# A change to a kernel

A Trainium2 kernel in raw Bass. Each change is traced through the code before it is run; then its result is given, and at the end why.

## The inputs

From the reference program:

~~~python
kernel_name = 'mk_lm_tower_d1_tok_ids1024_r4_3a3f6a'
~~~

The reference program's inputs, by name, type and shape:

~~~text
x: int32 [4, 512]
L0_tok_W: float32 [50257, 256]
L0_attn_Wq: float32 [256, 256]
L0_attn_bq: float32 [256]
L0_attn_Wk: float32 [256, 256]
L0_attn_bk: float32 [256]
L0_attn_Wv: float32 [256, 256]
L0_attn_bv: float32 [256]
L0_attn_Wo: float32 [256, 256]
L0_attn_bo: float32 [256]
L0_ffn_W_qkv: float32 [256, 768]
L0_ffn_b_qkv: float32 [768]
L0_ffn_W_gate: float32 [256, 8]
L0_ffn_b_gate: float32 [8]
L0_ffn_W_experts: float32 [8, 256, 256]
L0_ffn_b_experts: float32 [8, 256]
~~~

## The kernel

This version passes the check below. Parts that the changes do not touch are left out, as marked.

~~~python
from contextlib import ExitStack
import numpy as np
import concourse.bass as bass
from concourse import mybir
F32 = mybir.dt.float32
BF16 = mybir.dt.bfloat16
I32 = mybir.dt.int32
U32 = mybir.dt.uint32
ALU = mybir.AluOpType
ACT = mybir.ActivationFunctionType
AX = mybir.AxisListType
P = 128
B = 4
T = 512
NT = T // P
D = 256
NC = D // P
H = 16
HD = D // H
G = 4
GH = H // G
E = 8
TOP_K = 2
PARTS = 3
PRODUCTS = (((0, 1), (0, 2)), ((1, 0), (1, 1)), ((0, 0), (2, 0)))
THIRDS = len(PRODUCTS)
NB = 2 * THIRDS
SHIFT_ROW = NB * HD
KROWS = SHIFT_ROW + 2
VW = 32
VSTRIDE = 20
VCOLS = (H - 1) * VSTRIDE + VW
UNITS = G * NT
EPS = 1e-5
NEG = -1.0e38
SCALE = float(HD) ** -0.5
TWO_ONES = float(np.array([0x3F803F80], np.uint32).view(np.float32)[0])
LOCAL, FULL = 0, 1
LEAD = (7, 6)
TILES = (2, 4)
MAXIMA = (3, 4)
BANKS = (2, 4)
PV_LAG = (2, 1)
WARM, WARM_X = 6, 17
START_STACK, START_SHIFT = 15, 23
START_HEADS = {21: (0, 1), 22: (2, 3), 23: (4,), 24: (5,), 25: (6,)}
STAGES = ((LOCAL, 0), (LOCAL, 1), (LOCAL, 2), (FULL, 0), (LOCAL, 3), (FULL, 1), (FULL, 2), (FULL, 3))
LAST = len(STAGES) - 1
STAGE = {kb: s for s, kb in enumerate(STAGES)}
START = -1
PREPS = {
    START: (("local", 1, 11), ("local", 0, 0)),
    0: (("local", 1, -16), ("local", 2, 1)),
    1: (("out", 0, 0), ("full", 0, 9)),
    2: (("full", 0, -23), ("out", 1, 0), ("local", 3, 9)),
    3: (("out", 2, 0), ("full", 1, 9)),
    4: (("full", 1, -23), ("full", 2, 1), ("route", 0, 28), ("dense", 2, 32)),
    5: (("route", 0, -4), ("dense", 2, 0), ("out", 3, 0), ("full", 3, 9), ("experts", 0, 36)),
    6: (("full", 3, -23), ("experts", 0, 4), ("dense", 3, 29)),
    7: (("experts", 0, -28), ("dense", 3, -3), ("combine", 0, 2), ("combine", 1, 10)),
}
START_SLOTS, VS_ONES = 27, 5
HALF_SLOTS = 2 * UNITS
X_STEP = (6, 7)
Q_STEPS = {"first": (9, 10, 11, 12), "later": (9, 11, 13, 15)}
V_STEPS = {"first": (13, 14), "second": (14, 16), LOCAL: (10, 12), FULL: (8, 8, 9, 10)}
GATE_STEP, COMB_STEP, EB_STEP = 10, 22, (25, 27)
SPLIT_STEP = 20
BIAS_PRODUCTS = ((0, 0), (0, 1), (0, 2), (1, 0), (1, 1), (2, 0))
AO_STEP, WO_STEP = (2, 6), (8, 9)
GATE_STEPS, DENSE_GATE_STEPS = 16, 12
READ_LATER = ("q", "ex", "dx", "o", "eb", "route")
SPARSE = 2
PAIR_TILES = SPARSE * NT
EXPERT_TILES = 2 * PAIR_TILES + E
TILE_JOBS = EXPERT_TILES // 2
BLOCKS = 2 * NT * 2
ROUTE_STEPS = 13
SCATTER_STEP = 4
DENSE_JOBS = 2 * E
W_RING, X_RING, Y_RING = 5, 3, 2
LOAD_STEP, W_STEP, DENSE_W_STEP, STORE_STEP, ADD_STEP = -5, -3, -4, 4, 6
EX_BEFORE = {2: 0, 0: DENSE_JOBS, 3: DENSE_JOBS + TILE_JOBS}
W_BEFORE = {2: 0, 0: E, 3: E + EXPERT_TILES}
def at(b, per_batch, k):
    return b * per_batch + k
def summed_before(per_stage):
    return [sum(per_stage[STAGES[i][0]] for i in range(s)) for s in range(len(STAGES) + 1)]
ROWS_BEFORE = summed_before([H * n for n in TILES])
MAXIMA_BEFORE = summed_before([H * n for n in MAXIMA])
SCORES_BEFORE = summed_before([UNITS * n for n in BANKS])
V_BEFORE = summed_before([len(V_STEPS[kind]) for kind in (LOCAL, FULL)])
MASKS_BEFORE = summed_before([UNITS, 0])
def window_columns(w):
    if w < 2:
        return (0, P) if w == 0 else (P, 3 * P)
    return (w % 2) * 2 * P, (w % 2 + 1) * 2 * P
def maxima_up_to(s, k):
    return MAXIMA_BEFORE[s] + (k + 1 if STAGES[s][0] == FULL else k + 1 + k // 2 + 1)
def maxima_up_to_row(r):
    s = next(i for i in range(len(STAGES)) if ROWS_BEFORE[i] <= r < ROWS_BEFORE[i + 1])
    return maxima_up_to(s, r - ROWS_BEFORE[s])
def rows_beside(s, u):
    kind = STAGES[s][0]
    head = u + LEAD[kind]
    if head < H:
        return [(s, TILES[kind] * head + i) for i in range(TILES[kind])]
    if s == LAST:
        return []
    after = STAGES[s + 1][0]
    first, end = (-(-TILES[after] * LEAD[after] * (head - H + j) // LEAD[kind]) for j in (0, 1))
    return [(s + 1, k) for k in range(first, end)]
def gate_step_no(b, k):
    return GATE_STEPS * min(b, SPARSE) + DENSE_GATE_STEPS * max(b - SPARSE, 0) + k
def last_bank(n):
    if n < W_BEFORE[0]:
        return 2 * n + 1
    if n < W_BEFORE[3]:
        return EX_BEFORE[0] + (n - W_BEFORE[0]) // 2
    return EX_BEFORE[3] + 2 * (n - W_BEFORE[3]) + 1
def begun(s, t):
    per = BANKS[STAGES[s][0]]
    return SCORES_BEFORE[s] + per * (t // 2) + per // 2 * (t % 2) + 1
def first_rows(t):
    return [(0, TILES[LOCAL] * head + i) for head in START_HEADS.get(t, ()) for i in range(TILES[LOCAL])]
def units_times_v(s, u):
    units = []
    if u == 0 and s > 0:
        units.append((s - 1, UNITS - 1))
    if PV_LAG[STAGES[s][0]] <= u < UNITS:
        units.append((s, u - PV_LAG[STAGES[s][0]]))
    return units
def shift_turned(s, u):
    if u % 4 == 2 and (u < 12 or s < LAST):
        return G * s + u // 4 + 1
    return None
def shift_half(s, u):
    return 1 if u == 14 and FULL in (STAGES[s][0], STAGES[min(s + 1, LAST)][0]) else STAGES[s][0]
def output_turned(s, u):
    kind = STAGES[s][0]
    if u == 1 and s > 0:
        return G * s - 1
    if u % 4 == 2 - kind and u > 4:
        return G * s + u // 4 - 1
    return None
def q_step(p):
    return Q_STEPS["first" if p == 0 else "later"]
def v_step(p):
    return V_STEPS[("first", "second")[p] if p < 2 else STAGES[p][0]]
def prep_jobs(what, b, step):
    jobs = []
    if what in ("local", "full"):
        p = STAGE[(LOCAL, FULL)[what == "full"], b]
        jobs += [("x", p, c) for c in range(NC) if step == X_STEP[c]]
        jobs += [("q", p, i) for i in range(4) if step == q_step(p)[i]]
        jobs += [("v", p, j) for j, first in enumerate(v_step(p)) if step == first]
        if what == "full" and step == COMB_STEP:
            jobs.append(("comb", b, 0))
        if what == "full":
            jobs += [("eb", b, j) for j in range(2) if step == EB_STEP[j]]
    if what == "out":
        jobs += [("ao", b, c) for c in range(NC) if step == AO_STEP[c]]
        jobs += [("wo", b, j) for j in range(2) if step == WO_STEP[j]]
    if what == "route" and step == 0:
        jobs.append(("route", b, 0))
    if what == "experts":
        jobs += [(name, b, i) for name, first in (("xs", 0), ("ex", 2)) for i in range(TILE_JOBS)
                 if step == first + 2 * i]
    if what == "dense":
        jobs += [("dx", b, i) for i in range(DENSE_JOBS) if step == 2 * i]
    return jobs
def half_slot_jobs(s, t):
    if s > START and t < 0:
        s, t = s - 1, (START_SLOTS if s == 0 else HALF_SLOTS) + t
    jobs = [("shift", 0, 0)] if s == START and t == START_SHIFT else []
    if s > START:
        if t % 2 == shift_half(s, t // 2) and shift_turned(s, t // 2) is not None:
            jobs.append(("shift", shift_turned(s, t // 2), 0))
        if t % 2 == 1 and output_turned(s, t // 2) is not None:
            jobs.append(("o", output_turned(s, t // 2), 0))
    for what, b, first in PREPS[s]:
        jobs += prep_jobs(what, b, t - first)
    return [job for job in jobs if job[0] not in READ_LATER] + [job for job in jobs if job[0] in READ_LATER]
def all_jobs():
    jobs = []
    for s in range(START, len(STAGES)):
        jobs += [job for t in range(START_SLOTS if s == START else HALF_SLOTS) for job in half_slot_jobs(s, t)]
    return jobs + [("o", G * len(STAGES) - 1, 0)]
JOBS = all_jobs()
JOB = {job: n for n, job in enumerate(JOBS)}
def tower(nc, x, tok_w, wq, bq, wk, bk, wv, bv, wo, bo, wqkv, bqkv, wg, bg, wexp, bexp, out):
    with ExitStack() as ctx:
        def sb(name, shape, dt=F32):
            return ctx.enter_context(nc.sbuf_tensor(name, shape, dt))
        def sem(name):
            return ctx.enter_context(nc.semaphore(name))
        ids = sb("ids", [P, B * NT], I32)
        h = sb("h", [P, B * NT, D])
        xn_local = sb("xn_local", [P, NT, D])
        xn_full = [sb(f"xn_full{k}", [P, NT, D]) for k in (0, 1)]
        xT_local = sb("xT_local", [P, NC, T])
        xT_full = [sb(f"xT_full{k}", [P, NC, T]) for k in (0, 1)]
        AOT = xT_local
        w_q = sb("w_q", [P, NC, D])
        w_k = sb("w_k", [P, NC, D])
        w_v = sb("w_v", [P, NC, D])
        w_o = sb("w_o", [P, NC, D])
        w_qkv = sb("w_qkv", [P, NC, 3 * D + E])
        w_exp = [w_q, w_k, w_v] + [sb(f"w_exp{k}", [P, NC, D]) for k in range(W_RING - 3)]
        xs = [sb(f"xs{k}", [P, 2, D]) for k in range(X_RING)]
        exp_bias, bias_rest = (xs[k][0:E, 0, :] for k in (1, 2))
        bias_parts = xs[0][0:E, :, :].bitcast(BF16).rearrange("e j n -> e (j n)")[:, 0:PARTS * D]\
            .rearrange("e (a n) -> e a n", a=PARTS)
        xsT = [sb(f"xsT{k}", [P, 2 * NC * P]) for k in (0, 1)]
        ys = [sb(f"ys{k}", [P, 2, D]) for k in range(Y_RING)]
        qk_bias = [sb(f"qk_bias{k}", [P, 2, NC]) for k in (0, 1)]
        v_bias = [sb(f"v_bias{k}", [P, D]) for k in (0, 1)]
        o_bias = sb("o_bias", [P, D])
        gate_bias = sb("gate_bias", [P, E])
        parts = sb("parts", [P, 4, PARTS, T], BF16)
        rest = sb("rest", [P, 2, T])
        QS = [sb(f"QS{k}", [P, H, T], BF16) for k in (0, 1)]
        KS = [sb(f"KS{k}", [P, H, T], BF16) for k in (0, 1)]
        VS = [sb(f"VS{k}", [P, NT, VCOLS]) for k in range(3)]
        prob = sb("prob", [P, 2, GH, T])
        prob_local = prob[:, :, :, :].rearrange("p s i (a w) -> p s a i w", a=2)
        OT = sb("OT", [P, T])
        AO = sb("AO", [P, NT, D])
        AF = AO
        y = [buffer[:, k, :].rearrange("p (k d) -> p k d", k=TOP_K) for buffer in (xT_local, rest)
             for k in (0, 1)] + xs
        neg_max = [sb(f"neg_max{k}", [P, NT, H]) for k in (0, 1)]
        shift = sb("shift", [P, 2, GH, NT], BF16)
        shiftT = sb("shiftT", [2 * GH * NT, P], BF16)
        rden = sb("rden", [P, NT, GH])
        ident = sb("ident", [P, P])
        ident_bf = sb("ident_bf", [P, P], BF16)
        mask_q = sb("mask_q", [P, P], BF16)
        stats = sb("stats", [P, NT, 6])
        mean = sb("mean", [P, NT])
        var = sb("var", [P, NT])
        apart = sb("apart", [P, NT])
        rstd = sb("rstd", [P, NT])
        var_eps = sb("var_eps", [P, NT])
        minus_half = sb("minus_half", [P, NT])
        eps = sb("eps", [P, NT])
        first_exp = sb("first_exp", [P, NT])
        logit = sb("logit", [P, NT, E])
        neg_top = sb("neg_top", [P, NT])
        gexp = sb("gexp", [P, NT, E])
        gden = sb("gden", [P, NT])
        grec = sb("grec", [P, NT])
        above = sb("above", [P, NT, E, E])
        equal = sb("equal", [P, NT, E, E])
        comb_parts = sb("comb_parts", [P, NT, len(BIAS_PRODUCTS), E], BF16)
        comb_rest = sb("comb_rest", [P, NT, E])
        combT = sb("combT", [len(BIAS_PRODUCTS) * E, T], BF16)
        bias_stack = sb("bias_stack", [len(BIAS_PRODUCTS) * E, D], BF16)
        before = sb("before", [P, E, E])
        rank = sb("rank", [P, NT, E])
        chosen = sb("chosen", [P, NT, E])
        comb = [sb(f"comb{k}", [P, NT, E]) for k in (0, 1)]
        sel = sb("sel", [P, PAIR_TILES, E], BF16)
        pick = sb("pick", [P, PAIR_TILES, TOP_K, E])
        picked = sb("picked", [P, PAIR_TILES, TOP_K, E])
        weight = sb("weight", [P, PAIR_TILES, TOP_K])
        tri = sb("tri", [P, P], BF16)
# ... lines 268 to 285 left out
        SC = [ctx.enter_context(nc.psum_tensor(f"SC{i}", [P, T], F32)) for i in (0, 1)]
        ST = [ctx.enter_context(nc.psum_tensor(f"ST{i}", [P, T], F32)) for i in range(3)]
        OB = ctx.enter_context(nc.psum_tensor("OB", [P, T], F32))
        R = [ctx.enter_context(nc.psum_tensor(f"R{i}", [P, T], F32)) for i in (0, 1)]
        x_sorted = nc.dram_tensor("x_sorted", [EXPERT_TILES * P, D], F32).ap()
        y_sorted = nc.dram_tensor("y_sorted", [EXPERT_TILES * P, D], F32).ap()
        scratch = [nc.dram_tensor(f"scratch{s}", [4, HD, PARTS, 8, T], BF16).ap() for s in range(len(STAGES))]
# ... lines 293 to 367 left out
        QK_LOADS, OTHER_LOADS = 9, 10
        STACK_PIECES = 2 * THIRDS
        STACK_LOADS = 16 * STACK_PIECES
        STACK_SLOT = 2
        block = ctx.enter_context(nc.Block())
        def bank_of(job):
            return R[JOB[job] % 2]
        def xT_of(p):
            kind, b = STAGES[p]
            return xT_local if kind == LOCAL else xT_full[b % 2]
        def xn_of(p):
            kind, b = STAGES[p]
            return xn_local if kind == LOCAL or b >= SPARSE else xn_full[b]
        def dense_no(b, e):
            return at(b - SPARSE, E, e)
        def shift_row(s, g, j):
            row = QS[s % 2][SHIFT_ROW + j:SHIFT_ROW + j + 1, g * GH:(g + 1) * GH, :]
            return row.rearrange("o i (t c) -> o (i t) c", c=P)
        def ring_count(n, ring):
            return 16 * (n // ring + 1)
        def stack(queue, p, m, third, of_k, written, groups=(0, 2)):
# ... lines 389 to 394 left out
            part = scratch[p][2 * m + of_k][:, :, n, :].rearrange("r a n t -> r a (n t)")
            first, second = (product[of_k] for product in PRODUCTS[third])
            src = part[:, first:second + 1:second - first] if first < second else \
                part[:, first:first + 1].to_broadcast([HD, 2, part.shape[-1]])
            queue.dma_start((QS, KS)[of_k][p % 2][third:SHIFT_ROW:THIRDS, heads, :].rearrange("r n t -> r (n t)"), src)\
                .then_inc(s_stacked[p % 2][m] if p > 0 else s_first[2 * m + groups[0]], 16)
        @block.sync
        def _(sp):
# ... lines 403 to 422 left out
            def write_parts(p, m):
                for i in (2 * m, 2 * m + 1):
                    for a, s_part in enumerate((s_part1, s_part2, s_part3)):
                        sp.wait_ge(s_part, at(p, 4, i + 1))
                        sp.dma_start(scratch[p][i, :, a].rearrange("r n t -> n r t"), parts[:, i, a, :])\
                            .then_inc(s_written[m], 16)
            def shift_rows(group):
                s, g = group // G, group % G
                sp.wait_ge(s_shT, group + 1)
                for j in range(2):
                    sp.dma_start(shift_row(s, g, j), shiftT[j * GH * NT:(j + 1) * GH * NT, :]).then_inc(s_shrow, 16)
            out_v = out.rearrange("b (w p) d -> b p w d", p=P)
            def write_out(b):
                sp.wait_ge(s_yadd, at(b, G, G))
                if b < SPARSE:
                    sp.wait_ge(s_moe, at(b, 2 * NT, 2 * NT))
                else:
                    sp.wait_ge(s_dense, at(b - SPARSE, NT * E, NT * E))
                sp.dma_start(out_v[b], h[:, b * NT:(b + 1) * NT, :]).then_inc(s_out, 16)
            def write_columns(first, end):
                columns = slice(first * GH * HD, end * GH * HD)
                sp.wait_ge(s_yadd, at(B - 1, G, end))
                sp.dma_start(out_v[B - 1][:, :, columns], h[:, (B - 1) * NT:B * NT, columns]).then_inc(s_out, 16)
            def prep(what, b, step):
                if what in ("local", "full"):
                    p = STAGE[(LOCAL, FULL)[what == "full"], b]
                    if step == q_step(p)[1] + 4:
                        write_parts(p, 0)
                    if step == q_step(p)[3] + 4:
                        write_parts(p, 1)
                if what == "experts":
# ... lines 454 to 462 left out
            def stack_biases():
                sp.wait_ge(s_bias_parts, 4)
                for n, (_, a) in enumerate(BIAS_PRODUCTS):
                    sp.dma_start(bias_stack[n * E:(n + 1) * E, :], bias_parts[:, a, :]).then_inc(s_bias_stack, 16)
            def zero_sorted(j):
                sp.dma_start(x_sorted[j * P:(j + 1) * P, :], ys[0][:, 0, :]).then_inc(s_filled, 16)
            def load_sorted(i):
                if i == 0:
                    for b in range(SPARSE):
                        sp.wait_ge(s_sorted[b], 16 * NT * TOP_K)
                if i >= X_RING:
                    sp.wait_ge(s_xs_ps, i - X_RING + 1)
                sp.dma_start(xs[i % X_RING][:, :, :],
                             x_sorted[2 * i * P:2 * (i + 1) * P, :].rearrange("(j p) d -> p j d", p=P))\
                    .then_inc(s_xs[i % X_RING], 16)
            def store_outputs(i):
                sp.wait_ge(s_ys, i + 1)
                sp.dma_start(y_sorted[2 * i * P:2 * (i + 1) * P, :].rearrange("(j p) d -> p j d", p=P),
                             ys[i % Y_RING][:, :, :]).then_inc(s_stored[i % Y_RING], 16)
            def load_weights(b, e):
                n = W_BEFORE[b] + e
                if n == 0:
                    sp.wait_ge(s_qk_ps, at(STAGE[LOCAL, B - 1], 4, 4))
                    sp.wait_ge(s_v_ps, V_BEFORE[STAGE[LOCAL, B - 1] + 1])
                if n >= W_RING:
                    sp.wait_ge(s_ex_ps, last_bank(n - W_RING) + 1)
                sp.dma_start(w_exp[n % W_RING][:, :, :], wexp[e].rearrange("(c p) n -> p c n", p=P))\
                    .then_inc(s_w_dense[dense_no(b, e) % W_RING], 16)
            for t in range(START_SLOTS):
                for what, b, first in PREPS[START]:
                    prep(what, b, t - first)
                    for m in range(2):
                        if b == 0 and t - first == q_step(0)[2 * m + 1] + 4:
                            for g in range(2):
                                for third in range(THIRDS):
# ... lines 498 to 530 left out
        def _(pool):
# ... lines 532 to 537 left out
            def gather(b, first=0, end=NT):
                for t in range(b * NT + first, b * NT + end):
                    pool.indirect_dma_start(
                        h[:, t, :], None, tok_w,
                        bass.IndirectOffsetOnAxis(ap=ids[:, t:t + 1].bitcast(U32), axis=0),
                    ).then_inc(s_rows[b], 16)
            pool.wait_ge(s_ids, 16)
            gather(0)
            pool.wait_ge(s_zero, 6)
            for m in (ident, ident_bf):
                pool.affine_select(out=m[:, :], in_=m[:, :], compare_op=ALU.not_equal, fill=1.0, base=0,
                                   pattern=[[-1, P]], channel_multiplier=1).then_inc(s_const, 1)
            pool.affine_select(out=mask_q[:, :], in_=mask_q[:, :], compare_op=ALU.is_ge, fill=NEG, base=0,
                               pattern=[[-1, P]], channel_multiplier=1).then_inc(s_const, 1)
            pool.affine_select(out=before[:, :, :], in_=before[:, :, :], compare_op=ALU.is_gt, fill=0.0,
                               base=0, pattern=[[1, E], [-1, E]], channel_multiplier=0).then_inc(s_const, 1)
            gather(1, 0, NT // 2)
            def expert_constants():
                pool.iota(tile_int[:, :], [[1, EXPERT_TILES]], base=0, channel_multiplier=0).then_inc(s_iota, 1)
                pool.iota(row_int[:, :], [[0, 1]], base=0, channel_multiplier=1).then_inc(s_iota, 1)
                pool.memset(ys[0][:, 0, :], 0.0).then_inc(s_iota, 1)
                pool.memset(ones_bf[:, :], 1.0).then_inc(s_no, 1)
                pool.wait_ge(s_iota, 3)
                pool.tensor_copy(tile_no[:, :], tile_int[:, :]).then_inc(s_no, 1)
                pool.tensor_copy(row_no[:, :], row_int[:, :]).then_inc(s_no, 1)
                pool.wait_ge(s_no, 3)
                pool.tensor_scalar(tile_slot[:, :], tile_no[:, :], float(P), None, ALU.mult).then_inc(s_no, 1)
                pool.affine_select(out=tri[:, :], in_=ones_bf[:, :], compare_op=ALU.is_gt, fill=0.0, base=0,
                                   pattern=[[1, P]], channel_multiplier=-1).then_inc(s_no, 1)
            def sort_rows(n):
                b, t, k = n // (NT * TOP_K), n // TOP_K % NT, n % TOP_K
                if n == 0:
                    pool.wait_ge(s_filled, 16 * EXPERT_TILES)
                    pool.wait_ge(s_route, 8)
                pool.indirect_dma_start(
                    x_sorted, bass.IndirectOffsetOnAxis(ap=slots[:, b * NT + t, k:k + 1].bitcast(U32), axis=0),
                    xn_of(STAGE[FULL, b])[:, t, :], None).then_inc(s_sorted[b], 16)
            def gather_weights(j):
                n = W_BEFORE[0] + j
                if j == 0:
                    pool.wait_ge(s_route, 13)
                pool.wait_ge(s_ex_ps, last_bank(n - W_RING) + 1)
                pool.indirect_dma_start(
                    w_exp[n % W_RING][:, :, :].rearrange("p c n -> p (c n)"), None,
                    wexp.rearrange("e (p c) n -> (e p) (c n)", c=NC),
                    bass.IndirectOffsetOnAxis(ap=w_rows[:, j:j + 1].bitcast(U32), axis=0),
                ).then_inc(s_w_exp[j % W_RING], 16)
            def gather_output(n, k):
                if n == 0 and k == 0:
                    p = STAGE[FULL, B - 1]
                    pool.wait_ge(s_wo_ps, at(B - 1, 2, 2))
                    pool.wait_ge(s_part2, at(p, 4, 4))
                    pool.wait_ge(s_xs_ps, TILE_JOBS)
                    for j in range(Y_RING):
                        pool.wait_ge(s_stored[j], ring_count(TILE_JOBS - Y_RING + j, Y_RING))
                if n >= len(y) and k == 0:
                    pool.wait_ge(s_moe, 2 * (n - len(y) + 1))
                pool.indirect_dma_start(
                    y[n % len(y)][:, k, :], None, y_sorted,
                    bass.IndirectOffsetOnAxis(ap=slots[:, n, k:k + 1].bitcast(U32), axis=0),
                ).then_inc(s_y[n % len(y)], 16)
            def inv_std(p):
                pool.wait_ge(s_mv, at(p, 2, 2))
                pool.tensor_tensor(var_eps[:, :], var[:, :], eps[:, :], ALU.add).then_inc(s_eps, 1)
                pool.wait_ge(s_eps, p + 1)
                pool.tensor_tensor(rstd[:, :], var_eps[:, :], minus_half[:, :], ALU.pow).then_inc(s_rstd, 1)
            def third_part(p, i):
                pool.wait_ge(s_part2, at(p, 4, i + 1))
                pool.tensor_tensor(parts[:, i, 2, :], rest[:, i % 2, :], parts[:, i, 1, :],
                                   ALU.subtract).then_inc(s_part3, 1)
            def add_bo(b):
                pool.wait_ge(s_xn, at(STAGE[LOCAL, b], NT, NT))
                for t in range(NT):
                    pool.tensor_tensor(h[:, b * NT + t, :], h[:, b * NT + t, :], o_bias[:, :], ALU.add)\
                        .then_inc(s_hb, 1)
            def mask(s, u):
                pool.wait_ge(s_prob, SCORES_BEFORE[s] + BANKS[LOCAL] * (u + 1))
                own = prob_local[:, u % 2, u // 2 % 2, :, 0:P]
                pool.affine_select(out=own, in_=own, compare_op=ALU.is_ge, fill=0.0, base=0,
                                   pattern=[[0, GH], [1, P]], channel_multiplier=-1).then_inc(s_masked, 1)
            def split_biases():
                pool.wait_ge(s_w2, 16 * OTHER_LOADS)
                pool.tensor_copy(bias_parts[:, 0, :], exp_bias).then_inc(s_bias_parts, 1)
                pool.wait_ge(s_bias_parts, 1)
                pool.tensor_tensor(bias_rest, exp_bias, bias_parts[:, 0, :], ALU.subtract)\
                    .then_inc(s_bias_parts, 1)
                pool.wait_ge(s_bias_parts, 2)
                pool.tensor_copy(bias_parts[:, 1, :], bias_rest).then_inc(s_bias_parts, 1)
                pool.wait_ge(s_bias_parts, 3)
                pool.tensor_tensor(bias_parts[:, 2, :], bias_rest, bias_parts[:, 1, :], ALU.subtract)\
                    .then_inc(s_bias_parts, 1)
            def split_comb(b):
                n = at(b, 4, 0)
                pool.wait_ge(s_comb, b + 1)
                if b > 0:
                    pool.wait_ge(s_comb_ps, b)
                rows = comb[b % 2][:, :, :]
                pool.tensor_copy(comb_parts[:, :, 0:3, :], rows.unsqueeze(2).to_broadcast([P, NT, 3, E]))\
                    .then_inc(s_comb_parts, 1)
                pool.wait_ge(s_comb_parts, n + 1)
                pool.tensor_tensor(comb_rest[:, :, :], rows, comb_parts[:, :, 0, :], ALU.subtract)\
                    .then_inc(s_comb_parts, 1)
                pool.wait_ge(s_comb_parts, n + 2)
                pool.tensor_copy(comb_parts[:, :, 3:5, :], comb_rest[:, :, :].unsqueeze(2).to_broadcast([P, NT, 2, E]))\
                    .then_inc(s_comb_parts, 1)
                pool.wait_ge(s_comb_parts, n + 3)
                pool.tensor_tensor(comb_parts[:, :, 5, :], comb_rest[:, :, :], comb_parts[:, :, 3, :], ALU.subtract)\
                    .then_inc(s_comb_parts, 1)
            def add_attention(b, g):
                pool.wait_ge(s_norm, G * STAGE[FULL, b] + g + 1)
                pool.wait_ge(s_yb, at(b, 2, 2))
                if b >= SPARSE:
                    pool.wait_ge(s_dense, at(b - SPARSE, NT * E, NT * E))
                columns = slice(g * GH * HD, (g + 1) * GH * HD)
                rows = h[:, b * NT:(b + 1) * NT, columns]
                pool.tensor_tensor(rows, rows, AF[:, :, columns], ALU.add).then_inc(s_yadd, 1)
            def prep(what, b, step):
                if what in ("local", "full"):
                    p = STAGE[(LOCAL, FULL)[what == "full"], b]
                    if step == (3 if p == 1 else 1):
                        inv_std(p)
                    for i in range(4):
                        if step == q_step(p)[i] + 3:
                            third_part(p, i)
                    if what == "local" and step == (26 if p == 0 else q_step(p)[3] + 4):
                        add_bo(b)
                    if what == "full" and step == SPLIT_STEP:
                        split_comb(b)
                if what == "route":
                    for n in range(PAIR_TILES * TOP_K):
                        if step == SCATTER_STEP + n:
                            sort_rows(n)
                if what == "experts":
                    for j in range(EXPERT_TILES):
                        if step == W_STEP + j:
                            gather_weights(j)
                if what == "combine":
                    for n in range(NT * TOP_K):
                        if step == n:
                            gather_output(b * NT + n // TOP_K, n % TOP_K)
            for t in range(START_SLOTS):
                if t == 2:
                    gather(1, NT // 2, NT)
                if t == 17:
                    gather(2)
                if t == 18:
                    expert_constants()
                for what, b, first in PREPS[START]:
                    prep(what, b, t - first)
                if t == 16:
                    pool.wait_ge(s_w, 16 * QK_LOADS)
            for s in range(len(STAGES)):
                kind, b = STAGES[s]
                for u in range(UNITS):
                    if kind == LOCAL:
                        mask(s, u)
                    if (s, u) == (0, 4):
                        gather(3)
                    if (s, u) == (0, 12):
                        split_biases()
                    for t in (2 * u, 2 * u + 1):
                        if s >= STAGE[LOCAL, B - 1]:
                            pool.wait_ge(s_st_ps, begun(s, t))
                        for what, c, first in PREPS[s]:
                            prep(what, c, t - first)
                    group = output_turned(s, u)
                    if group is not None and group < G * LAST and STAGES[group // G][0] == FULL:
                        add_attention(STAGES[group // G][1], group % G)
                    if s == LAST and u >= UNITS - G + 1:
                        add_attention(B - 1, u - (UNITS - G + 1))
        @block.scalar
        def _(act):
            def first_part(p, i):
                kind = STAGES[p][0]
                act.wait_ge(s_qk_ps, at(p, 4, i + 1))
                if p > 0:
                    act.wait_ge(s_written[i // 2], 32 * PARTS * p)
                act.activation(parts[:, i, 0, :], bank_of(("q", p, i))[:, :], ACT.Identity,
                               bias=qk_bias[kind][:, i % 2, i // 2:i // 2 + 1]).then_inc(s_part1, 1)
            def second_part(p, i):
                act.wait_ge(s_rest, at(p, 4, i + 1))
                act.copy(parts[:, i, 1, :], rest[:, i % 2, :]).then_inc(s_part2, 1)
            def copy_x(p, c):
                kind, b = STAGES[p]
                act.wait_ge(s_x_ps, at(p, NC, c + 1))
                if kind == FULL and b > 1:
                    act.wait_ge(s_qk_ps, at(STAGE[FULL, b - 2], 4, 4))
                    act.wait_ge(s_v_ps, V_BEFORE[STAGE[FULL, b - 2] + 1])
                if kind == LOCAL and b == 3:
                    act.wait_ge(s_wo_ps, at(1, 2, 2))
                elif kind == LOCAL and b > 0:
                    act.wait_ge(s_qk_ps, at(p, 4, 0))
                act.copy(xT_of(p)[:, c, :], bank_of(("x", p, c))[:, :]).then_inc(s_xT, 1)
            def copy_AO(b, c):
                act.wait_ge(s_ao_ps, at(b, NC, c + 1))
                if b in (0, 2):
                    act.wait_ge(s_qk_ps, at(STAGE[LOCAL, b // 2 + 2], 4, 4))
                else:
                    act.wait_ge(s_wo_ps, at(b, 2, 0))
                act.copy(AOT[:, c, :], bank_of(("ao", b, c))[:, :]).then_inc(s_ao, 1)
            def copy_sorted(i):
                act.wait_ge(s_xs_ps, i + 1)
                if i >= 2:
                    act.wait_ge(s_ex_ps, EX_BEFORE[0] + i - 1)
                act.copy(xsT[i % 2][:, :], bank_of(("xs", 0, i))[:, :]).then_inc(s_xsT, 1)
            def copy_shift(group):
                act.wait_ge(s_shT_ps, group + 1)
                if group > 0:
                    act.wait_ge(s_shrow, 32 * group)
                turned = bank_of(("shift", group, 0))[:, :].bitcast(BF16)
                act.copy(shiftT[:, :], turned[0:2 * GH * NT, 0:P]).then_inc(s_shT, 1)
            def copy_OT(group):
                act.wait_ge(s_pv, NT * (group + 1))
                if group > 0:
                    act.wait_ge(s_OT_ps, group)
                act.copy(OT[:, :], OB[:, :]).then_inc(s_OT, 1)
            def exps(s, u, e):
                kind = STAGES[s][0]
                n = SCORES_BEFORE[s] + BANKS[kind] * u + e
                unit = s * UNITS + u
                if e == 0:
                    of_local = kind == LOCAL and not (u < 2 and s > 0 and STAGES[s - 1][0] == FULL)
                    behind = 4 if of_local else 2
                    if unit >= behind:
                        act.wait_ge(s_pv, unit - behind + 1)
                act.wait_ge(s_st_ps, n + 1)
                src = ST[n % 3]
                if kind == FULL:
                    act.activation(prob[:, u % 2, e, :], src[:, :], ACT.Exp, scale=SCALE).then_inc(s_prob, 1)
                else:
                    w = 2 * P if u % NT < NT - 1 else P
                    act.activation(prob_local[:, u % 2, u // 2 % 2, 2 * e:2 * e + 2, 0:w],
                                   src[:, :].rearrange("p (i w) -> p i w", i=2)[:, :, 0:w],
                                   ACT.Exp, scale=SCALE).then_inc(s_prob, 1)
            def prep(what, b, step):
                if what in ("local", "full"):
                    p = STAGE[(LOCAL, FULL)[what == "full"], b]
                    for c in range(NC):
                        if step == X_STEP[c]:
                            copy_x(p, c)
                    if what == "full" and step == GATE_STEP + 1:
                        act.wait_ge(s_gs, gate_step_no(b, 6))
                        act.activation(gexp[:, :, :], logit[:, :, :], ACT.Exp).then_inc(s_gexp, 1)
                    for i in range(4):
                        if step == q_step(p)[i] + (1 if p == 0 else 2):
                            second_part(p, i)
                    for i in range(4):
                        if step == q_step(p)[i]:
                            first_part(p, i)
                    if what == "full" and step == COMB_STEP:
# ... lines 788 to 802 left out
            act.wait_ge(s_w, 16 * QK_LOADS)
            for t in range(START_SLOTS):
                if t == START_STACK:
                    for third in range(THIRDS):
                        stack(act, 0, 0, third, 1, 1, groups=(0, 1))
                if t == START_SHIFT:
                    copy_shift(0)
                    act.wait_ge(s_shT, 1)
# ... lines 811 to 837 left out
        def _(dve):
            def row_stats(p, t):
                kind, b = STAGES[p]
                if t == 0 and kind == LOCAL:
                    dve.wait_ge(s_rows[b], 16 * NT)
                elif t == 0:
                    dve.wait_ge(s_h2, at(b, 2, 2))
                dve.bn_stats(stats[:, t, :], h[:, b * NT + t, :]).then_inc(s_stats, 1)
# ... lines 846 to 858 left out
            def norm_apply(p, t):
                kind, b = STAGES[p]
                if t == 0:
                    dve.wait_ge(s_rstd, p + 1)
                    if p > 0:
                        dve.wait_ge(s_x_ps, at(p, NC, 0))
                dve.tensor_scalar(xn_of(p)[:, t, :], h[:, b * NT + t, :], mean[:, t:t + 1], rstd[:, t:t + 1],
                                  ALU.subtract, ALU.mult).then_inc(s_xn, 1)
            def leave_rest(p, i):
                kind = STAGES[p][0]
                dve.wait_ge(s_part1, at(p, 4, i + 1))
                if 4 * p + i >= 2:
                    dve.wait_ge(s_part3, at(p, 4, i - 1))
                dve.scalar_tensor_tensor(out=rest[:, i % 2, :], in0=bank_of(("q", p, i))[:, :],
                                         scalar=qk_bias[kind][:, i % 2, i // 2:i // 2 + 1],
                                         in1=parts[:, i, 0, :], op0=ALU.add, op1=ALU.subtract)\
                    .then_inc(s_rest, 1)
# ... lines 876 to 888 left out
            def maxima(s, k):
# ... lines 890 to 906 left out
                if (k + 1) % (n * GH) == 0:
# ... lines 908 to 911 left out
                    if group > 0:
                        dve.wait_ge(s_shT_ps, group)
                    first, second = (shift[:, j, :, :].rearrange("p i t -> p t i") for j in (0, 1))
                    dve.tensor_copy(first, own).then_inc(s_sh1, 1)
                    dve.wait_ge(s_sh1, group + 1)
                    dve.tensor_tensor(second, own, first, ALU.subtract).then_inc(s_sh, 1)
            def attention_before(s, g):
                if s > 0:
                    kind, b = STAGES[s - 1]
                    if kind == FULL:
                        dve.wait_ge(s_yadd, at(b, G, g + 1))
                    else:
                        dve.wait_ge(s_ao_ps, at(b, NC, g // 2 + 1))
# ... lines 925 to 938 left out
            def add_projected(b, j):
                dve.wait_ge(s_hb, at(b, NT, NT))
                dve.wait_ge(s_wo_ps, at(b, 2, j + 1))
                rows = h[:, b * NT + 2 * j:b * NT + 2 * j + 2, :]
                dve.tensor_tensor(rows, bank_of(("wo", b, j))[:, :].rearrange("p (t n) -> p t n", t=2), rows,
                                  ALU.add).then_inc(s_h2, 1)
            def gate_step(b, ins, k):
                ins.then_inc(s_gs, 1)
                dve.wait_ge(s_gs, gate_step_no(b, k))
            def gate_logits(b):
                dve.wait_ge(s_gs, gate_step_no(b, NT))
                gate_step(b, dve.tensor_reduce(neg_top[:, :], logit[:, :, :], AX.X, ALU.max, negate=True), 5)
                gate_step(b, dve.tensor_tensor(logit[:, :, :], logit[:, :, :],
                                               neg_top[:, :].unsqueeze(2).to_broadcast([P, NT, E]), ALU.add), 6)
# ... lines 953 to 986 left out
            def route_step(ins, k):
                ins.then_inc(s_route, 1)
                dve.wait_ge(s_route, k)
# ... lines 990 to 1003 left out
            def row_slots():
                route_step(dve.tensor_tensor(
                    picked[:, :, :, :], pick[:, :, :, :],
                    position[:, :, :].unsqueeze(2).to_broadcast([P, PAIR_TILES, TOP_K, E]), ALU.mult), 6)
                route_step(dve.tensor_reduce(slot_f[:, :, :], picked[:, :, :, :], AX.X, ALU.add), 7)
                route_step(dve.tensor_copy(slots[:, :, :], slot_f[:, :, :]), 8)
            def tile_experts():
                route_step(dve.tensor_tensor(ends[:, :], base[:, :], blocks[:, :], ALU.add), 9)
                route_step(dve.tensor_tensor(
                    ended[:, :, :], ends[:, :].unsqueeze(1).to_broadcast([P, EXPERT_TILES, E]),
                    tile_no[:, :].unsqueeze(2).to_broadcast([P, EXPERT_TILES, E]), ALU.is_le), 10)
                route_step(dve.tensor_reduce(tile_expert[:, :], ended[:, :, :], AX.X, ALU.add), 11)
                route_step(dve.tensor_scalar(tile_row[:, :], tile_expert[:, :], E - 1.0, float(P), ALU.min,
                                                ALU.mult), 12)
                route_step(dve.tensor_scalar(w_rows[:, :], tile_row[:, :], row_no[:, 0:1], None, ALU.add), 13)
            def add_biases(b, j):
                dve.wait_ge(s_eb_ps, at(b, 2, j + 1))
                rows = h[:, b * NT + 2 * j:b * NT + 2 * j + 2, :]
                dve.tensor_tensor(rows, bank_of(("eb", b, j))[:, :].rearrange("p (t n) -> p t n", t=2), rows,
                                  ALU.add).then_inc(s_yb, 1)
            def keep_outputs(i):
                dve.wait_ge(s_ex_ps, EX_BEFORE[0] + i + 1)
                if i == 0:
                    dve.wait_ge(s_filled, 16 * EXPERT_TILES)
                if i >= Y_RING:
                    dve.wait_ge(s_stored[i % Y_RING], ring_count(i - Y_RING, Y_RING))
                dve.tensor_copy(ys[i % Y_RING][:, :, :],
                                bank_of(("ex", 0, i))[:, :].rearrange("p (j d) -> p j d", j=2)).then_inc(s_ys, 1)
# ... lines 1032 to 1056 left out
            def prep(what, b, step):
                if what in ("local", "full"):
                    p = STAGE[(LOCAL, FULL)[what == "full"], b]
                    if step in (0, 1):
# ... lines 1061 to 1088 left out
            def half_slot(s, t, rows):
                for name, of, i in half_slot_jobs(s, t - 1):
                    if name == "q":
                        leave_rest(of, i)
                    if name == "o":
                        normalise(of)
                    if name == "eb":
                        add_biases(of, i)
                    if name == "ex":
                        keep_outputs(i)
                    if name == "dx":
                        add_expert(of, i)
                    if name == "route":
                        expert_blocks()
                for step in rows:
                    maxima(*step)
                for what, b, first in PREPS[s]:
                    prep(what, b, t - first)
            def set_ones(k):
                dve.memset(KS[k][SHIFT_ROW:KROWS, :, :].bitcast(F32), TWO_ONES).then_inc(s_ones, 1)
            for k in range(2):
                set_ones(k)
            for t in range(START_SLOTS):
                half_slot(START, t, first_rows(t))
                if t == VS_ONES:
                    for v in VS:
                        dve.memset(v[:, :, :], 1.0).then_inc(s_ones, 1)
# ... lines 1116 to 1134 left out
        def _(pe):
            def claim(job):
# ... lines 1137 to 1167 left out
                return bank_of(job)
            def keep_warm(n):
                for _ in range(n):
                    pe.matmul(OB[:, 0:D], ident[:, :], w_q[:, 0, :], start=True, stop=True)
            def turn_x(p, c):
                bank = claim(("x", p, c))
                for t in range(NT):
                    pe.wait_ge(s_xn, at(p, NT, t + 1))
                    mm = pe.transpose(bank[:, t * P:(t + 1) * P], xn_of(p)[:, t, c * P:(c + 1) * P], ident[:, :])
                mm.then_inc(s_x_ps, 1)
# ... lines 1178 to 1203 left out
            def turn_comb(b):
                turned = claim(("comb", b, 0))[:, :].bitcast(BF16)
                pe.wait_ge(s_comb_parts, at(b, 4, 4))
                for t in range(NT):
                    mm = pe.transpose(turned[0:len(BIAS_PRODUCTS) * E, t * P:(t + 1) * P],
                                      comb_parts[:, t, :, :].rearrange("p n e -> p (n e)"), ident_bf[:, :])
                mm.then_inc(s_comb_ps, 1)
            def expert_bias(b, j):
                bank = claim(("eb", b, j))
                pe.wait_ge(s_combT, b + 1)
                if b == 0:
                    pe.wait_ge(s_bias_stack, 16 * len(BIAS_PRODUCTS))
                for t in (2 * j, 2 * j + 1):
                    mm = pe.matmul(bank[:, (t % 2) * D:(t % 2 + 1) * D], combT[:, t * P:(t + 1) * P], bias_stack[:, :],
                                   start=True, stop=True)
                mm.then_inc(s_eb_ps, 1)
            def turn_AO(b, c):
                bank = claim(("ao", b, c))
                pe.wait_ge(s_norm, G * STAGE[LOCAL, b] + 2 * (c + 1))
                for t in range(NT):
                    mm = pe.transpose(bank[:, t * P:(t + 1) * P], AO[:, t, c * P:(c + 1) * P], ident[:, :])
                mm.then_inc(s_ao_ps, 1)
# ... lines 1226 to 1281 left out
            def turn_shift(group):
                turned = claim(("shift", group, 0))[:, :].bitcast(BF16)
                pe.wait_ge(s_sh, group + 1)
                pe.transpose(turned[0:2 * GH * NT, 0:P], shift[:, :, :, :].rearrange("p j i t -> p (j i t)"),
                             ident_bf[:, :]).then_inc(s_shT_ps, 1)
            def turn_O(group):
                bank = claim(("o", group, 0))
                pe.wait_ge(s_OT, group + 1)
                for t in range(NT):
                    mm = pe.transpose(bank[:, t * P:(t + 1) * P], OT[:, t * P:(t + 1) * P], ident[:, :])
                mm.then_inc(s_OT_ps, 1)
            def half_slot(s, t, rows):
                rows = list(rows)
                def between():
                    while rows:
                        row_scores(*rows.pop(0))
                for n, (name, of, i) in enumerate(half_slot_jobs(s, t)):
                    if n == 2:
                        between()
                    if name == "shift":
                        turn_shift(of)
                    if name == "o":
                        turn_O(of)
                    if name == "x":
                        turn_x(of, i)
                    if name == "q":
                        project_qk(of, i, between)
                    if name == "v":
                        project_v(of, i, between)
                    if name == "ao":
                        turn_AO(of, i)
                    if name == "wo":
                        project_out(of, i, between)
                    if name == "comb":
                        turn_comb(of)
                    if name == "eb":
                        expert_bias(of, i)
                    if name == "route":
                        count_rows()
                    if name == "xs":
                        turn_sorted(i)
                    if name == "ex":
                        expert(i, between)
                    if name == "dx":
                        dense_expert(of, i, between)
                between()
            def row_scores(s, k):
                kind = STAGES[s][0]
                n = TILES[kind]
                head, i = k // n, k % n
                r = ROWS_BEFORE[s] + k
                if r >= 2:
                    pe.wait_ge(s_max, maxima_up_to_row(r - 2))
                if s == 0 and head % GH == 0 and i == 0:
                    pe.wait_ge(s_first[head // GH], STACK_LOADS)
                if s > 0 and head % 8 == 0 and i == 0:
                    pe.wait_ge(s_stacked[s % 2][head // 8], STACK_LOADS * ((s + 1) // 2))
                bank, Q, K = SC[r % 2], QS[s % 2], KS[s % 2]
                if kind == FULL:
                    pe.matmul(bank[:, :], Q[0:SHIFT_ROW, head, i * P:(i + 1) * P], K[0:SHIFT_ROW, head, :],
                              start=True, stop=True).then_inc(s_sc_ps, 1)
                    return
                for w in (2 * i, 2 * i + 1):
                    first, last = window_columns(w)
                    pe.matmul(bank[:, first:last], Q[0:SHIFT_ROW, head, w * P:(w + 1) * P],
                              K[0:SHIFT_ROW, head, max(w - 1, 0) * P:(w + 1) * P],
                              start=(w % 2 == 0), stop=False, skip_group_check=True)
                own = bank[:, :].rearrange("p (w k) -> p w k", w=2)[:, :, (i > 0) * P:((i > 0) + 1) * P]
                pe.matmul(own, ident_bf[:, :], mask_q[:, :].unsqueeze(1).to_broadcast([P, 2, P]), start=False,
                          stop=True, skip_group_check=True).then_inc(s_sc_ps, 1)
            def scores(s, u, e):
                kind = STAGES[s][0]
                g, kt = u // NT, u % NT
                n = SCORES_BEFORE[s] + BANKS[kind] * u + e
                if kt == 0 and e == 0:
                    pe.wait_ge(s_shrow, 32 * (G * s + g + 1))
                if n >= 3:
                    pe.wait_ge(s_prob, n - 2)
                keys, bank, Q, K = slice(kt * P, (kt + 1) * P), ST[n % 3], QS[s % 2], KS[s % 2]
                if kind == FULL:
                    mm = pe.matmul(bank[:, :], K[0:KROWS, g * GH + e, keys], Q[0:KROWS, g * GH + e, :],
                                   start=True, stop=True)
                else:
                    w = 2 * P if kt < NT - 1 else P
                    for i in range(2):
                        head = g * GH + 2 * e + i
                        mm = pe.matmul(bank[:, i * 2 * P:i * 2 * P + w], K[0:KROWS, head, keys],
                                       Q[0:KROWS, head, kt * P:kt * P + w], start=(i == 0), stop=(i == 1),
                                       skip_group_check=True)
                mm.then_inc(s_st_ps, 1)
            def times_v(s, u):
                kind = STAGES[s][0]
                g, kt = u // NT, u % NT
                if kind == LOCAL:
                    pe.wait_ge(s_masked, MASKS_BEFORE[s] + u + 1)
                else:
                    pe.wait_ge(s_prob, SCORES_BEFORE[s] + BANKS[FULL] * (u + 1))
                if kind == FULL and u < NT or u in (0, 2):
                    pe.wait_ge(s_v, V_BEFORE[s] + (u if kind == FULL else u // 2) + 1)
                if kt == 0 and G * s + g > 0:
                    pe.wait_ge(s_OT, G * s + g)
                w = 2 * P if kt < NT - 1 else P
                columns = slice(0, T) if kind == FULL else slice(kt * P, kt * P + w)
                for i in range(GH):
                    p_of = prob[:, u % 2, i, :] if kind == FULL else prob_local[:, u % 2, u // 2 % 2, i, 0:w]
                    v = (g * GH + i) * VSTRIDE
                    mm = pe.matmul(OB[VW * i:VW * (i + 1), columns], VS[s % 3][:, kt, v:v + VW], p_of,
                                   start=(kt == 0), stop=(kt == NT - 1), skip_group_check=True)
                mm.then_inc(s_pv, 1)
            def slot(s, u):
                kind = STAGES[s][0]
                rows = rows_beside(s, u)
                quarters = [rows[i * len(rows) // 4:(i + 1) * len(rows) // 4] for i in range(4)]
                per = BANKS[kind] // 2
                for e in range(per):
                    scores(s, u, e)
                for step in quarters[0]:
                    row_scores(*step)
                half_slot(s, 2 * u, quarters[1])
                for e in range(per, 2 * per):
                    scores(s, u, e)
                for step in quarters[2]:
                    row_scores(*step)
                for step in units_times_v(s, u):
                    times_v(*step)
                half_slot(s, 2 * u + 1, quarters[3])
                if kind == LOCAL and u == UNITS - 1:
                    times_v(s, u - 1)
            pe.wait_ge(s_const, 4)
            pe.wait_ge(s_w, 16 * QK_LOADS)
            keep_warm(WARM)
            for t in range(START_SLOTS):
                if t == WARM_X:
                    keep_warm(2)
                half_slot(START, t, first_rows(t))
            keep_warm(2)
            pe.wait_ge(s_ones, 5)
            pe.wait_ge(s_w2, 16 * OTHER_LOADS)
            for s in range(len(STAGES)):
                for u in range(UNITS):
                    slot(s, u)
            times_v(LAST, UNITS - 1)
            turn_O(G * len(STAGES) - 1)
_INS = ['x', 'L0_tok_W', 'L0_attn_Wq', 'L0_attn_bq', 'L0_attn_Wk', 'L0_attn_bk', 'L0_attn_Wv', 'L0_attn_bv',
        'L0_attn_Wo', 'L0_attn_bo', 'L0_ffn_W_qkv', 'L0_ffn_b_qkv', 'L0_ffn_W_gate', 'L0_ffn_b_gate',
        'L0_ffn_W_experts', 'L0_ffn_b_experts']
def kernel(**inputs):
    import concourse.bacc as bacc
    from concourse.bass_utils import run_bass_kernel_spmd
    nc = bacc.Bacc("TRN2", target_bir_lowering=False, num_devices=1)
    arrays, args = {}, []
    for name in _INS:
        a = np.asarray(inputs[name])
        if name == 'x':
            a = a.reshape(B * NT, P).T
        a = np.ascontiguousarray(a)
        arrays[f"in_{name}"] = a
        args.append(nc.dram_tensor(f"in_{name}", a.shape, mybir.dt.from_np(a.dtype), kind="ExternalInput").ap())
    out = nc.dram_tensor("out", (B, T, D), F32, kind="ExternalOutput").ap()
    tower(nc, *args, out)
    result = run_bass_kernel_spmd(nc, [arrays], core_ids=[0])
    return result.results[0]["out"]
~~~

## The check

Each version is built for the chip and then run in the instruction-level simulator with its race detector on. The run must end, and the outputs must be finite and agree with the reference within bounds. A version can fail by a data race, a semaphore race, a deadlock, NaN or inf, wrong values, a read of memory that it has not written, or a refusal by the build. The simulator fills memory that was never written with NaN and refuses most reads of bytes that still belong to an earlier tile.

## Change 1, to the kernel above

~~~diff
--- before.py
+++ after.py
@@ -42,15 +42,15 @@
 BANKS = (2, 4)
 PV_LAG = (2, 1)
 WARM, WARM_X = 6, 17
-START_STACK, START_SHIFT = 15, 23
-START_HEADS = {21: (0, 1), 22: (2, 3), 23: (4,), 24: (5,), 25: (6,)}
+START_STACK, START_SHIFT = 15, 24
+START_HEADS = {20: (0,), 21: (1,), 22: (2,), 23: (3,), 24: (4,), 25: (5, 6)}
 STAGES = ((LOCAL, 0), (LOCAL, 1), (LOCAL, 2), (FULL, 0), (LOCAL, 3), (FULL, 1), (FULL, 2), (FULL, 3))
 LAST = len(STAGES) - 1
 STAGE = {kb: s for s, kb in enumerate(STAGES)}
 START = -1
 PREPS = {
     START: (("local", 1, 11), ("local", 0, 0)),
-    0: (("local", 1, -16), ("local", 2, 1)),
+    0: (("local", 1, -15), ("local", 2, 1)),
     1: (("out", 0, 0), ("full", 0, 9)),
     2: (("full", 0, -23), ("out", 1, 0), ("local", 3, 9)),
     3: (("out", 2, 0), ("full", 1, 9)),
@@ -59,11 +59,11 @@
     6: (("full", 3, -23), ("experts", 0, 4), ("dense", 3, 29)),
     7: (("experts", 0, -28), ("dense", 3, -3), ("combine", 0, 2), ("combine", 1, 10)),
 }
-START_SLOTS, VS_ONES = 27, 5
+START_SLOTS, VS_ONES = 26, 5
 HALF_SLOTS = 2 * UNITS
 X_STEP = (6, 7)
-Q_STEPS = {"first": (9, 10, 11, 12), "later": (9, 11, 13, 15)}
-V_STEPS = {"first": (13, 14), "second": (14, 16), LOCAL: (10, 12), FULL: (8, 8, 9, 10)}
+Q_STEPS = {"first": (9, 10, 11, 12), "second": (10, 11, 14, 16), "later": (9, 11, 13, 15)}
+V_STEPS = {"first": (13, 14), "second": (19, 21), LOCAL: (10, 12), FULL: (8, 8, 9, 10)}
 GATE_STEP, COMB_STEP, EB_STEP = 10, 22, (25, 27)
 SPLIT_STEP = 20
 BIAS_PRODUCTS = ((0, 0), (0, 1), (0, 2), (1, 0), (1, 1), (2, 0))
@@ -144,7 +144,7 @@
         return G * s + u // 4 - 1
     return None
 def q_step(p):
-    return Q_STEPS["first" if p == 0 else "later"]
+    return Q_STEPS[("first", "second")[p] if p < 2 else "later"]
 def v_step(p):
     return V_STEPS[("first", "second")[p] if p < 2 else STAGES[p][0]]
 def prep_jobs(what, b, step):
@@ -1414,7 +1414,6 @@
                 if t == WARM_X:
                     keep_warm(2)
                 half_slot(START, t, first_rows(t))
-            keep_warm(2)
             pe.wait_ge(s_ones, 5)
             pe.wait_ge(s_w2, 16 * OTHER_LOADS)
             for s in range(len(STAGES)):
~~~

### Trace

1. The hunks, in order.
 - `START_SHIFT` goes 23→24. `START_HEADS` is spread over t=20..25. These touch banks `SC`, `R` and semaphores `s_max`, `s_sh`, `s_shT`.
 - `PREPS[0]`: `("local", 1, -16)` becomes -15.
 - `START_SLOTS` goes 27→26. It bounds every start loop and the wrap in `half_slot_jobs`.
 - `Q_STEPS` gains "second" (10, 11, 14, 16). `V_STEPS["second"]` becomes (19, 21). These touch `parts`, `rest`, the `R` banks and the write, stack and `add_bo` steps.
 - `q_step(1)` now picks "second".
 - The last `keep_warm(2)` before the main loop (writes to `OB`) is removed.

2. Continuity of local 1. In START it has `first` 11 and t runs 0..25, so its steps run 0..14. In stage 0 the step is t+15, starting at 15. No step is dropped or repeated. The old pair was 27-11=16 with -16, and the new one is 26-11=15 with -15. `half_slot_jobs(0, -1)` maps to (START, 25), the true last slot.

3. Job placement for p=1.
 - x falls at steps 6, 7 (t=17, 18).
 - q falls at t=21, 22, 25 of START and t=1 of stage 0.
 - v falls at stage 0, t=4 and t=6.
 - Local 2 in stage 0 (`first` 1) has x at t=7, 8 and q from t=10.

 Does `copy_x(2, 0)` overwrite `xT_local` before `project_v(1, 1)` at t=6 has read it? It waits `s_x_ps` for x(2,0), which PE issues at t=7, after both v jobs. The Trainium skill's TensorE page says matmuls start and complete in program order, so this count covers the v reads.

4. `rest` and `parts` for p=1. `third_part` falls at steps 13, 14, 17, 19. `leave_rest` falls at 11, 12, 15, 17, one slot after each job.
 - `leave_rest(1, 2)` waits `s_part3` ≥ 4+1=5, met by third_part(1,0) at step 13.
 - `leave_rest(1, 3)` waits 6, met at step 14.
 - `first_part(1, 0)` waits `s_written[0]` ≥ 96. `write_parts(0, 0)` is at t=14 and gives 6 DMAs × 16 = 96.
 - `write_parts(1, 0)` is at step 15 (stage 0, t=0), and `write_parts(1, 1)` at step 20 (t=5). Each waits its own part semaphores.

 The reuse of these buffers stays covered by those waits.

5. Start heads. The new table holds heads 0..6, seven heads, equal to `LEAD[LOCAL]` = 7, so `rows_beside(0, 0)` goes on with head 7. The order is ascending, so `ROWS_BEFORE` numbering holds. `row_scores` waits `s_first[0]` at head 0 and `s_first[1]` at head 4, whatever the slot.

6. Shift at t=24. Group 0 is complete after head 3, k=7, since (7+1) % (2·4) = 0, and head 3 sits at t=23. DVE issues it in its slot 23. PE turns the shift at t=24 and waits `s_sh` ≥ 1. ACT's `copy_shift(0)` at t=24 waits `s_shT_ps` from that same PE slot. Can this close a cycle? DVE slot 23 needs `leave_rest(1, 1)`, whose `first_part` ACT issued at t=22. No cycle appears. `claim`, parts of `maxima` and some SP lines are left out and not judged.

7. Removed `keep_warm(2)`. It only wrote `OB[:, 0:D]`, with no increment and no wait. `times_v` starts its own groups with `start=(kt == 0)`. No wait goes with the removal, and `pe.wait_ge(s_ones, 5)` stays.

8. Which fixed step constants depended on 27 slots? Pool's prep holds `if what == "local" and step == (26 if p == 0 else q_step(p)[3] + 4): add_bo(b)`. For p=0, `PREPS[START]` has `("local", 0, 0)`, so the step equals t. The loop is `for t in range(START_SLOTS)`. With 27, t=26 was reached as the last slot. With 26, t ends at 25. Does stage 0 pick it up? `PREPS[0]` holds only `("local", 1, -15)` and `("local", 2, 1)`, and no later entry is `("local", 0, …)`. Hence `add_bo(0)` is never issued.

9. Consequence in semaphore values. `add_bo` is the printed source of `s_hb`, +4 per batch.
 - `add_bo(1)`: `q_step(1)[3] + 4` = 20, stage 0, t=5, giving 4.
 - `add_bo(2)`: step 19 with `first` 1, stage 0, t=20, giving 8.
 - `add_bo(3)`: step 19 with `first` 9, stage 2, t=28, giving 12.

 That is the final total: 12 instead of 16.

10. Consumers. `add_projected(b, j)` does `dve.wait_ge(s_hb, at(b, NT, NT))`, that is 4, 8, 12, 16.
 - Batch 0 waits 4, met by `add_bo(1)`. It adds to rows that never received `o_bias`.
 - Batch 1 waits 8, met by `add_bo(2)`.
 - Batch 2, in stage 3, waits 12, met by `add_bo(3)`.
 - Batch 3 (`("out", 3, 0)` in stage 5) waits 16 with 12 as the ceiling, so DVE stops there for good.

 Could a left-out line add four increments? The Pool prep body and its loops are printed in full. The only unprinted Pool lines are the six at its start, before the ids have arrived and before any gather, where this bias add could not belong.

11. What the stall holds. `s_h2` for batch 3 never reaches its count, and `row_stats` of (FULL, 3) needs it. DVE is in order, so its later maxima never issue. PE then waits on `s_max`, Pool on `s_st_ps`, and SP on `s_yadd` for the outputs. The run cannot end.

12. Does anything fail earlier? The missing add removes an access to `h` rather than adding one. Batches 0..2 pass waits whose counts imply that their own `add_bo`, where issued, is done, since batch b's count is met only after `add_bo(b+1)`. No race follows. The missing `o_bias` in batch 0 is at most a finite value error, and outputs are compared only after a run that ends.

13. Forecast: the retimed q, v, head and shift steps hold. Cutting the start to 26 slots drops the step-26 `add_bo(0)`, leaving `s_hb` at 12 against a wait for 16. That holds on every schedule and is met before any comparison of values, so a deadlock is expected.

Verdict before the run: it deadlocks (chance of passing: 3 in 100).

### Result

The version deadlocked.

~~~text
DeadlockException: Deadlock detected!
simulate(): machine quiescent with 9 timeline(s) still parked — deadlock:
  Core 0: DVE is stuck at I-4180 (EventSemaphore, just before kernel.py:943): bo_added (Sem150) is 12 and must be >= 16. Everything found on this core that adds to it has run; PL I-1113 (TensorTensor, kernel.py:611) is the last in program order.
  Core 0: PL is stuck at I-1278 (RegisterMove, just before kernel.py:572): transposed_scores (Sem142) is 212 and must be >= 213. PE I-7366 (Matmult, kernel.py:1362) would add 1, but comes 6 instructions after I-7358, where PE is stuck; 171 more instructions would add to it.
  Core 0: SP is stuck at I-626 (EventSemaphore, just before kernel.py:399): transposed_scores (Sem142) is 212 and must be >= 213. PE I-7366 (Matmult, kernel.py:1362) would add 1, but comes 6 instructions after I-7358, where PE is stuck; 171 more instructions would add to it.
  Core 0: ACT is stuck at I-2453 (Activation, kernel.py:766): transposed_scores (Sem142) is 212 and must be >= 213. PE I-7366 (Matmult, kernel.py:1362) would add 1, but comes 6 instructions after I-7358, where PE is stuck; 171 more instructions would add to it.
  Core 0: PE is stuck at I-7358 (EventSemaphore, just before kernel.py:1233): h2 (Sem154) is 6 and must be >= 7. DVE I-4181 (TensorTensor, kerne
~~~

## Trying a fix

Step 8 found this fault, and steps 9 and 10 counted it: the message's bo_added is s_hb, 12 where DVE needs 16 for batch 3's add_projected, because add_bo(0) at step 26 falls outside the 26 start slots. Tying that step to START_SLOTS restores the four increments and the bias.

~~~diff
--- before.py
+++ after.py
@@ -660,5 +660,5 @@
                         if step == q_step(p)[i] + 3:
                             third_part(p, i)
-                    if what == "local" and step == (26 if p == 0 else q_step(p)[3] + 4):
+                    if what == "local" and step == (START_SLOTS - 1 if p == 0 else q_step(p)[3] + 4):
                         add_bo(b)
                     if what == "full" and step == SPLIT_STEP:
~~~

With first 0 the step equals t, so add_bo(0) is issued at t=25, after third_part(1, 1) and before stage 0. Its s_xn wait needs 4, long reached, and s_hb then runs 4, 8, 12, 16 in batch order. The ordering of the o_bias load is likely unchanged, since no Pool wait stood between. The remaining risk is a fault in the retimed stage 5 to 7 work or in values, which the stall hid. Chance of passing: 92 in 100.

The patched version passed the check.

The pass confirms that `add_bo(0)`, issued at t = 25, closes the deadlock, and that the retimed steps run clean to the end together; the patched version was not run on a chip. This cures the fault: the bias add and its `s_xn` wait return, and nothing of the change is given up. An earlier slot after the normalisation, once `o_bias` is known to be loaded, or an entry in stage 0, might also carry it. The forecast's remark on the `o_bias` load leans on left-out lines. Its phrase "the retimed stage 5 to 7 work" is wrong: the change retimes only the start and stage 0, and stages 5 to 7 keep their steps.

## Why change 1 failed

The rule is plain counting in the code: a job whose step is compared inside a loop exists only if the loop reaches that step, and a count that is short stays short for every later batch. Before the change, the last start slot had t = 26, the very step of the literal, so that slot alone protected the call.

On a chip this would hang too: the Trainium skill's page on debugging hangs lists unsatisfiable semaphore waits as a cause (not run).

The trace in hindsight. The forecast was right, by the real cause. Steps 8 to 10 decided it.

Step 11 has two false details. "PE then waits on `s_max`": PE is stuck on `h2` ≥ 7 with 6. "SP on `s_yadd` for the outputs": SP is stuck on `transposed_scores` ≥ 213 with 212. Its Pool wait on `s_st_ps` is right.

Step 6 left `claim` and parts of `maxima` unjudged. The patched version's pass shows that the moved shift and heads make no cycle in the simulator. The missing bias in batch 0, which step 12 noted, came from the same absent call and went with it.

To carry over. When a change shortens a software-pipelined loop, or moves an entry in it, check that every step number compared inside it is still reached, by the new last trip or by a later entry that carries the same job on, and recount each semaphore whose increments that step issues against its highest wait.
